# Rework of the last attention phase's tail, the split placement of the last routing chunk, and the split constant load in the first phase

A Trainium2 kernel in raw Bass, reviewed for correctness before it was run.

## The reference

~~~python
import numpy as np
import jax
import jax.numpy as jnp
def _softmax(x, axis=-1):
    return jax.nn.softmax(x, axis=axis)
def _gelu(x):
    return jax.nn.gelu(x, approximate=True)
def _silu(x):
    return jax.nn.silu(x)
def _sigmoid(x):
    return jax.nn.sigmoid(x)
def _layernorm(x, axis=-1, eps=1e-05):
    m = jnp.mean(x, axis=axis, keepdims=True)
    v = jnp.var(x, axis=axis, keepdims=True)
    return (x - m) / jnp.sqrt(v + eps)
def _scatter_add(tgt, idx, src, axis=0):
    return tgt.at[idx].add(src)
def _segment_sum(src, seg, n):
    return jax.ops.segment_sum(src, seg, n)
kernel_name = 'mk_macaron_d1_jaxref_r8_068b1b'
def setup_inputs(seed: int=0):
    np.random.seed(seed)
    _w = jnp.asarray
    def _L0_attn_setup():
        import jax, jax.numpy as jnp
        import numpy as np
        HEADS = 16
        PHI = (1.0 + np.sqrt(5.0)) / 2.0
        def phi_bias(L):
            pos = jnp.arange(L, dtype=jnp.float32) * PHI % 1.0
            dist = jnp.abs(pos[:, None] - pos[None, :])
            return jnp.log(jnp.exp(-dist) + 1e-08)
        key = jax.random.key(seed)
        k1, k2, k3, k4 = jax.random.split(key, 4)
        B, L, D = (2, 256, 128)
        x = jax.random.normal(k1, (B, L, D), dtype=jnp.float32)
        w_qkv = jax.random.normal(k2, (D, 3 * D), dtype=jnp.float32) * D ** (-0.5)
        w_proj = jax.random.normal(k3, (D, D), dtype=jnp.float32) * D ** (-0.5)
        b_proj = jax.random.normal(k4, (D,), dtype=jnp.float32) * 0.01
        return {'x': x, 'w_qkv': w_qkv, 'w_proj': w_proj, 'b_proj': b_proj}
    _L0_attn_in = _L0_attn_setup()
    def _L0_ffn_setup():
        import jax, jax.numpy as jnp
        import numpy as np
        DIM = 128
        HIDDEN = 512
        E = 8
        B, S = (2, 512)
        key = jax.random.key(seed)
        ks = jax.random.split(key, 8)
        sd = 1.0 / np.sqrt(DIM)
        sh = 1.0 / np.sqrt(HIDDEN)
        return {'x': jax.random.normal(ks[0], (B, S, DIM), dtype=jnp.float32), 'router_w': jax.random.uniform(ks[1], (DIM, E), jnp.float32, -sd, sd), 'router_b': jax.random.uniform(ks[2], (E,), jnp.float32, -sd, sd), 'w1': jax.random.uniform(ks[3], (E, DIM, 2 * HIDDEN), jnp.float32, -sd, sd), 'b1': jax.random.uniform(ks[4], (E, 2 * HIDDEN), jnp.float32, -sd, sd), 'w2': jax.random.uniform(ks[5], (E, HIDDEN, DIM), jnp.float32, -sh, sh), 'b2': jax.random.uniform(ks[6], (E, DIM), jnp.float32, -sh, sh)}
    _L0_ffn_in = _L0_ffn_setup()
    _d = {'L0_attn_x': _L0_attn_in['x'], 'L0_attn_w_qkv': _L0_attn_in['w_qkv'], 'L0_attn_w_proj': _L0_attn_in['w_proj'], 'L0_attn_b_proj': _L0_attn_in['b_proj'], 'L0_ffn_router_w': _L0_ffn_in['router_w'], 'L0_ffn_router_b': _L0_ffn_in['router_b'], 'L0_ffn_w1': _L0_ffn_in['w1'], 'L0_ffn_b1': _L0_ffn_in['b1'], 'L0_ffn_w2': _L0_ffn_in['w2'], 'L0_ffn_b2': _L0_ffn_in['b2']}
    _x0 = _d['L0_attn_x']
    _d['L0_attn_x'] = jax.random.normal(jax.random.fold_in(jax.random.key(seed), 1), (4, 1024, 128), dtype=_x0.dtype)
    del _x0
    return _d
def reference(L0_attn_x, L0_attn_w_qkv, L0_attn_w_proj, L0_attn_b_proj, L0_ffn_router_w, L0_ffn_router_b, L0_ffn_w1, L0_ffn_b1, L0_ffn_w2, L0_ffn_b2):
    def _L0_attn_ref(x, w_qkv, w_proj, b_proj):
        import jax, jax.numpy as jnp
        import numpy as np
        HEADS = 16
        PHI = (1.0 + np.sqrt(5.0)) / 2.0
        def phi_bias(L):
            pos = jnp.arange(L, dtype=jnp.float32) * PHI % 1.0
            dist = jnp.abs(pos[:, None] - pos[None, :])
            return jnp.log(jnp.exp(-dist) + 1e-08)
        B, L, D = x.shape
        H = HEADS
        Dh = D // H
        scale = Dh ** (-0.5)
        qkv = (x @ w_qkv).reshape(B, L, 3, H, Dh)
        q = jnp.transpose(qkv[:, :, 0], (0, 2, 1, 3))
        k = jnp.transpose(qkv[:, :, 1], (0, 2, 1, 3))
        v = jnp.transpose(qkv[:, :, 2], (0, 2, 1, 3))
        attn = jnp.einsum('bhid,bhjd->bhij', q, k) * scale
        attn = attn + phi_bias(L)[None, None]
        attn = jax.nn.softmax(attn, axis=-1)
        out = jnp.einsum('bhij,bhjd->bhid', attn, v)
        out = jnp.transpose(out, (0, 2, 1, 3)).reshape(B, L, D)
        return out @ w_proj + b_proj
    def _L0_ffn_ref(x, router_w, router_b, w1, b1, w2, b2):
        import jax, jax.numpy as jnp
        import numpy as np
        DIM = 128
        HIDDEN = 512
        E = 8
        B, S = (2, 512)
        logits = jnp.einsum('bsd,de->bse', x, router_w) + router_b
        probs = jax.nn.softmax(logits, axis=-1)
        top1 = jnp.argmax(probs, axis=-1)
        out = jnp.zeros_like(x)
        for i in range(E):
            h = jnp.einsum('bsd,df->bsf', x, w1[i]) + b1[i]
            a, g = jnp.split(h, 2, axis=-1)
            y = jnp.einsum('bsh,hd->bsd', a * jax.nn.sigmoid(g), w2[i]) + b2[i]
            out = out + jnp.where((top1 == i)[..., None], y, 0.0)
        return out
    x = L0_attn_x
    x = x + 0.5 * _L0_ffn_ref(_layernorm(x, axis=-1), L0_ffn_router_w, L0_ffn_router_b, L0_ffn_w1, L0_ffn_b1, L0_ffn_w2, L0_ffn_b2)
    x = x + _L0_attn_ref(_layernorm(x, axis=-1), L0_attn_w_qkv, L0_attn_w_proj, L0_attn_b_proj)
    x = x + 0.5 * _L0_ffn_ref(_layernorm(x, axis=-1), L0_ffn_router_w, L0_ffn_router_b, L0_ffn_w1, L0_ffn_b1, L0_ffn_w2, L0_ffn_b2)
    return x
_drawn_inputs = setup_inputs
def setup_inputs(seed=0):
    import zlib
    import numpy as np
    out = dict(_drawn_inputs(seed))
    spreads = {}
    factors = {'L0_attn_b_proj': 3.85, 'L0_ffn_b1': 3.219}
    for name, (base, spread) in spreads.items():
        noise = np.random.default_rng([zlib.crc32(name.encode()), seed]).standard_normal(out[name].shape)
        drawn = base * np.exp(spread * noise) if base else spread * noise
        out[name] = jnp.asarray(drawn.astype(out[name].dtype))
    for name, factor in factors.items():
        out[name] = (out[name] * factor).astype(out[name].dtype)
    return out
~~~

## The kernel before

This version passed the check below.

Parts that the change does not touch are left out, as marked.

~~~python
from contextlib import ExitStack
import concourse.bass as bass
from concourse import mybir
P = 128
D = 128
B, L = 4, 1024
NTOK = B * L
NT = NTOK // P
HEADS, DH = 16, 8
NHEAD = B * HEADS
E, HID = 8, 512
ET = NT + E - 1
MAGIC = float(3 << 29)
MAGIC2 = float(3 << 30)
MIDDLE = NTOK // 2
CT = 8
CHUNKS = NT // CT
OFFS = 2 * P
KCOLS = NTOK // OFFS
EMPTY = P
ROW = 2 * D
W1 = 2 * HID + 2 * HID // P
KT = L // P
HALF = 512
QUART = 256
VW = DH + 1
COMBO = 9 * DH
BIAS0, BIASN = COMBO, 6 * KT
MAX0 = BIAS0 + BIASN
TROWS = MAX0 + 2
SLOTS = 5
PARTS = "mhl", "hml"
STORES = 4
SROWS = 4 * DH
DIMSTEP = HEADS * 2 * L
SLOTSTEP = DH * DIMSTEP
BATCHSTEP = SLOTS * SLOTSTEP
PBLK = L
AHEAD = 5
LEAD = 2
RUNUP = 5
XBUF = 4
NBUF = 4
LN_EPS = 1e-5
ALU = mybir.AluOpType
ACT = mybir.ActivationFunctionType
AX = mybir.AxisListType
# ... lines 48 to 51 left out
C_ID, C_TRI, C_ONE, C_IOTA, C_CARRY, C_TILE = 0, 128, 256, 384, 392, 464
C_DUMP = C_TILE + ET
C_MASK = C_DUMP + 1
C_SLOT = C_MASK + E
C_DIAG = C_SLOT + 2 * ET
C_END = C_DIAG + KT * P
M_OFF, M_COL, M_VAL = 0, OFFS * 2, OFFS * 2 + KCOLS * CT
M_END = M_VAL + NT
class Mem:
    def __init__(self, nc, ctx):
        self.nc, self.ctx = nc, ctx
    def sb(self, name, shape, dt=F32):
        return self.ctx.enter_context(self.nc.sbuf_tensor(name, shape, dt))
    def ps(self, name, shape, dt=F32):
        return self.ctx.enter_context(self.nc.psum_tensor(name, shape, dt))
    def sem(self, name):
        return self.ctx.enter_context(self.nc.semaphore(name))
def store_rows(eng, d, g, n):
    to = d.stored[g.turn][0:NTOK].rearrange("(p t) r -> p t r", p=P)
    eng.dma_start(to[:, 4 * n:4 * n + 4, :], g.xn[:, 4 * n:4 * n + 4, :]).then_inc(g.s_put, 16)
def load_first_layer(sp, d, g, e):
    sp.dma_start(g.w1[:, e * W1:(e + 1) * W1], d.w1[:, e * W1:(e + 1) * W1]).then_inc(g.s_w, 16)
def load_second_layer(sp, d, g, e):
    sp.dma_start(g.w2[:, e * HID:(e + 1) * HID], d.w2[:, e * HID:(e + 1) * HID]).then_inc(g.s_w, 16)
def store_empty(eng, d, g):
    eng.dma_start(d.stored[g.turn][NTOK:, :], d.padding).then_inc(g.s_put, 16)
def load_rows(pool, d, g, i):
    pool.indirect_dma_start(
        out=g.xs[:, i % XBUF, :], out_offset=None, in_=d.stored[g.turn],
        in_offset=bass.IndirectOffsetOnAxis(ap=g.idx[:, i:i + 1], axis=0)).then_inc(g.s_xs[i % XBUF], 16)
def load_first_rows(pool, d, g):
    pool.wait_ge(g.s_put, 16 * (NT // 4 + 1))
# ... lines 84 to 96 left out
class Router:
# ... lines 98 to 147 left out
    def row(self, c):
        s = c % 2
        return self.v.tensor_tensor(self.row_[:, s], self.hot_[:, s, :, 1:CT + 1].rearrange("p e j -> p j e"),
                                    self.psL[c % len(self.psL)][:, CT * E:2 * CT * E].rearrange("p (j e) -> p j e", e=E), ALU.mult)
    def rank(self, c):
        return self.v.tensor_reduce(self.rank_[:, c % 2], self.row_[:, c % 2], AX.X, ALU.add)
    def near(self, c):
        return self.v.tensor_scalar(self.near_[:, c % 2], self.rank_[:, c % 2], -float(OFFS - 1) / 2, MAGIC2,
                                    ALU.add, ALU.add)
    def split(self, c):
        s = c % 2
        self.v.tensor_scalar(self.col_[:, s], self.near_[:, s], -MAGIC2, None, ALU.add)
        return self.v.scalar_tensor_tensor(out=self.off_[:, s], in0=self.near_[:, s], scalar=-MAGIC2,
                                           in1=self.rank_[:, s], op0=ALU.add, op1=ALU.subtract)
    def one_column(self, c):
        s = c % 2
        return self.v.tensor_tensor(self.onek[:, s],
                                    self.g.marks[:, M_COL:M_COL + KCOLS * CT].rearrange("p (k j) -> p k j", j=CT),
                                    self.col_[:, s].unsqueeze(1).to_broadcast([P, KCOLS, CT]), ALU.is_equal)
    def name(self, c):
        s = c % 2
        value = self.g.marks[:, M_VAL + c * CT:M_VAL + (c + 1) * CT]
        return self.v.tensor_tensor(self.named[:, s], self.onek[:, s],
                                    value.unsqueeze(1).to_broadcast([P, KCOLS, CT]), ALU.mult)
    def mark_rows(self, c):
        s = c % 2
        pairs = [P, CT // 2, OFFS, 2]
        return self.v.tensor_tensor(self.hot_off[:, s],
                                    self.g.marks[:, M_OFF:M_OFF + OFFS * 2].rearrange("p (o b) -> p o b", b=2)
                                    .unsqueeze(1).to_broadcast(pairs),
                                    self.off_[:, s].rearrange("p (a b) -> p a b", b=2).unsqueeze(2)
                                    .to_broadcast(pairs), ALU.is_equal)
    def mark_columns(self, c):
        s = c % 2
        return self.v.tensor_tensor(self.hot_col[:, s],
                                    self.named[:, s].unsqueeze(2).to_broadcast([P, KCOLS, E, CT]),
                                    self.hot16_[:, s].unsqueeze(1).to_broadcast([P, KCOLS, E, CT]), ALU.mult)
def use_group(nc, pe, r, xT, n):
    s, at = n // 2 % len(r.psL), n % 2 * 4 * E
    for j in range(4):
        last = nc.tensor.matmul(r.psL[s][:, at + j * E:at + (j + 1) * E], xT[:, n % 2, j * D:(j + 1) * D],
                                r.g.wr[:], start=True, stop=True)
    return last
def rank_chunk(nc, pe, r, c):
    s, at = c % 2, CT * E
    out = r.psL[c % len(r.psL)][:, at:at + CT * E].rearrange("p (j e) -> p j e", e=E)
    nc.tensor.matmul(out, r.g.const[:, C_TRI:C_TRI + P],
                     r.hot_[:, s, :, 1:CT + 1].rearrange("p e j -> p j e"), start=True, stop=False)
    return nc.tensor.matmul(out, r.g.const[:, C_ONE:C_ONE + P],
                            r.upto[:, s, :, 0:CT].rearrange("p e j -> p j e"), start=False, stop=True)
def count_tokens(nc, pe, r, p):
    last = nc.tensor.matmul(p.counts[:, 0:E], r.g.const[:, C_ONE:C_ONE + P], r.upto[:, (CHUNKS - 1) % 2, :, CT],
                            start=True, stop=True)
    last.then_inc(p.s_cnt, 1)
def enter_chunk(nc, pe, r, c):
    pe.wait_ge(r.s_hot, c + 1)
    for j in range(CT):
        last = nc.tensor.matmul(r.table, r.hot_col[:, c % 2, :, :, j].rearrange("p k e -> p (k e)"),
                                r.hot_off[:, c % 2, j // 2, :, j % 2], start=(c == 0 and j == 0),
                                stop=(c == CHUNKS - 1 and j == CT - 1), skip_group_check=True)
    last.then_inc(r.s_in, 1)
def copy_table(nc, act, r):
    act.wait_ge(r.s_in, CHUNKS)
    nc.scalar.copy(r.copy[:], r.table).then_inc(r.s_copy, 1)
def pick_tokens(nc, pe, p, r, ids):
    pe.wait_ge(r.s_copy, 1)
    pe.wait_ge(p.s_slot, 1)
# ... lines 215 to 257 left out
def phase_first(nc, d, g):
    groups = NT // 4
    with ExitStack() as ctx:
# ... lines 261 to 263 left out
        def sb(name, shape, dt=F32):
            return m.sb(f"{name}_first", shape, dt)
        def banks(name, count):
            return [m.ps(f"{name}{s}_first", [P, HALF]) for s in range(count)]
        stats, mv = sb("stats", [P, CHUNKS, CT, 6]), sb("mv", [P, CHUNKS, CT, 2])
        var, std, rstd, less = (sb(n, [P, CHUNKS, CT]) for n in ("var", "std", "rstd", "less"))
        xT = sb("xT", [P, 2, HALF])
        psT, psL = banks("psT", 2), banks("psL", CHUNKS)
        psI = m.ps("psI_first", [P, HALF])
        s_var, s_std, s_rs, s_xn, s_xa, s_tp, s_xT, s_used = (
            sem(n) for n in ("var", "std", "rs", "xn", "xa", "tp", "xT", "used"))
        s_upto, s_rank, s_small, s_marks = (sem(n) for n in ("upto", "rank", "small", "marks"))
        xn, xt = g.xn, g.xt
        s_src = {n: sem(f"src{n}") for n in (0, 1, 2, 4, 6)}
        router = Router(nc, m, "first", g, psL, psI[:, 0:OFFS])
        plan = Plan(m, "first", m.ps("psC_first", [P, HALF]))
        warm = sb("warm", [1, 1])
        ids = psT[0][:, 0:ET]
        block = ctx.enter_context(nc.Block(no_gpsimd_drain=True))
        def live(c):
            return 0 <= c < CHUNKS
        def load_x(eng, n, count):
            eng.dma_start(xt[:, 4 * n:4 * (n + count), :],
                          d.x[:, n * HALF:(n + count) * HALF].rearrange("p (j d) -> p j d", d=D))\
                .then_inc(s_src[n], 16)
        @block.sync
        def _(sp):
            load_x(sp, 0, 1)
            load_x(sp, 1, 1)
            sp.dma_start(g.const[:, 0:C_DIAG], d.const[:, 0:C_DIAG]).then_inc(s_small, 16)
            load_x(sp, 2, 2)
            load_x(sp, 6, 2)
            sp.dma_start(g.marks[:], d.marks).then_inc(s_marks, 16)
            store_empty(sp, d, g)
            for n in range(groups):
                load_first_layer(sp, d, g, n)
                load_second_layer(sp, d, g, n)
                if n == 0:
                    sp.wait_ge(s_xn, 1)
# ... lines 303 to 310 left out
        def _(dve):
            def statistics(c, lo=0, hi=CT):
                for j in range(lo, hi):
                    nc.vector.bn_stats(stats[:, c, j, :], xt[:, CT * c + j, :])
            def aggregate(c, lo=0, hi=CT):
                for j in range(lo, hi):
                    nc.vector.bn_aggr(mv[:, c, j, :], stats[:, c, j, :])
            def variance(c, lo=0, hi=CT):
                nc.vector.tensor_scalar(var[:, c, lo:hi], mv[:, c, lo:hi, 1], LN_EPS, None, ALU.add)\
                    .then_inc(s_var, 1)
            def inverse(c, count, lo=0, hi=CT):
                dve.wait_ge(s_std, count)
                nc.vector.reciprocal(rstd[:, c, lo:hi], std[:, c, lo:hi])
                dve.drain()
                nc.vector.scalar_tensor_tensor(out=less[:, c, lo:hi], in0=mv[:, c, lo:hi, 0], scalar=-1.0,
                                               in1=rstd[:, c, lo:hi], op0=ALU.mult, op1=ALU.mult).then_inc(s_rs, 1)
            def normalise_first():
                for j in range(4):
# ... lines 329 to 345 left out
            for c in (1, 2):
# ... lines 347 to 352 left out
                if c == 1:
                    inverse(1, 3)
            dve.wait_ge(s_small, 3 * 16)
            for t in range(0, CHUNKS + 1):
                choose, place = live(t), live(t - 1)
# ... lines 358 to 360 left out
                if place:
                    dve.wait_ge(s_rank, t)
                    router.row(t - 1)
                dve.drain()
# ... lines 365 to 379 left out
                if choose:
                    router.number(t)
                if place:
                    router.split(t - 1)
                if t == 0:
                    aggregate(3)
                dve.drain()
                if choose:
                    router.pick(t)
                if place:
                    if t == 1:
                        dve.wait_ge(s_marks, 16)
                    router.one_column(t - 1)
                if t == 0:
                    variance(3)
                dve.drain()
                if choose:
                    router.hot(t)
                    router.carry(t)
# ... lines 399 to 402 left out
                if choose:
                    router.scan(t).then_inc(s_upto, 1)
                if t == 1:
                    inverse(3, 5)
                if place:
                    if t >= 3:
                        dve.wait_ge(router.s_in, t - 2)
                    router.mark_rows(t - 1)
                    router.mark_columns(t - 1).then_inc(router.s_hot, 1)
                dve.drain()
            plan_tiles(nc, dve, g, plan, ids)
            ready_first_tile(nc, dve, g)
        @block.tensor
        def _(pe):
            pe.wait_ge(s_small, 3 * 16)
            def turn(n):
                if n == 0:
                    pe.wait_ge(s_xn, 1)
                else:
                    pe.wait_ge(s_xa, n)
                if n >= 2:
                    pe.wait_ge(s_xT, n - 1)
                for j in range(4):
                    last = nc.tensor.transpose(psT[n % 2][:, j * D:(j + 1) * D], xn[:, 4 * n + j, 0:D], g.ident)
                last.then_inc(s_tp, 1)
            def use(n):
                pe.wait_ge(s_xT, n + 1)
                use_group(nc, pe, router, xT, n).then_inc(s_used, 1)
            def logits(c):
                for n in (2 * c, 2 * c + 1):
                    turn(n)
                for n in (2 * c, 2 * c + 1):
                    use(n)
            def rank(c):
                pe.wait_ge(s_upto, c + 1)
                rank_chunk(nc, pe, router, c).then_inc(s_rank, 1)
            logits(0)
            logits(1)
# ... lines 441 to 454 left out
        def _(act):
            act.dma_start(g.wr[:], d.router_w).then_inc(s_small, 16)
            act.dma_start(g.br[:], d.router_b.partition_broadcast(P)).then_inc(s_small, 16)
            load_x(act, 4, 2)
            def normalise(n):
# ... lines 460 to 465 left out
            def turned(n):
# ... lines 467 to 469 left out
                nc.scalar.copy(xT[:, n % 2, :], psT[n % 2][:]).then_inc(s_xT, 1)
            def root_of(c, count, lo=0, hi=CT):
                act.wait_ge(s_var, count)
                nc.scalar.activation(std[:, c, lo:hi], var[:, c, lo:hi], ACT.Sqrt).then_inc(s_std, 1)
            root_of(0, 1, 0, 4)
            root_of(0, 2, 4, 8)
# ... lines 476 to 491 left out
def phase_attend(nc, d, g):
    groups = NT // 4
    with ExitStack() as ctx:
# ... lines 495 to 505 left out
        ORDER = [0, 4, 1, 5, 2]
# ... lines 507 to 549 left out
        def _(dve):
            nc.vector.tensor_scalar(minus[:], g.ident, -1.0, None, ALU.mult).then_inc(s_prep, 1)
            nc.vector.tensor_scalar(g.wqkv[:, 0:D], g.wqkv[:, 0:D], float(DH) ** -0.5, None, ALU.mult)\
                .then_inc(s_prep, 1)
# ... lines 554 to 685 left out
def phase_experts(nc, d, g, tag):
    to = d.results[tag]
    with ExitStack() as ctx:
# ... lines 689 to 700 left out
        S = {n: m.sem(f"s_{n}{tag}") for n in
# ... lines 702 to 704 left out
        T = ET
# ... lines 706 to 713 left out
        def _(sp):
            if tag == "a":
                sp.dma_start(g.const[:, C_DIAG:], d.const[:, C_DIAG:]).then_inc(g.s_later, 16)
                sp.dma_start(g.wqkv[:], d.w_qkv).then_inc(g.s_later, 16)
                sp.dma_start(g.wproj[:], d.w_proj).then_inc(g.s_later, 16)
# ... lines 719 to 740 left out
        def _(pe):
            pe.wait_ge(g.s_w, 16 * (2 * E + 1))
            def step(i, r, at, q):
                s = r % 2
                if live(at, 0):
# ... lines 746 to 774 left out
        def _(dve):
            def expert(i):
                return dve.value_load(g.eid[0:1, bass.ds(i, 1)], min_val=0, max_val=E - 1)
            def step(i, r, at, q):
                s = r % 2
                if live(at, -1):
# ... lines 781 to 814 left out
        def _(act):
            def step(i, r, at, q):
                s = r % 2
                if live(at, 0):
# ... lines 819 to 824 left out
                                                    psG[s][:, c * P:(c + 1) * P], ACT.Sigmoid,
                                                    bias=w1s[:, s, b:b + 1])
                    last.then_inc(S["sig"], 1)
                if live(at, -1):
                    act.wait_ge(S["xt"], i + 2)
                    if later(at, -1, 2):
                        act.wait_ge(S["h"], 2 * i)
                    nc.scalar.copy(xsT[:, 1 - s, :], psX[:, 0:P]).then_inc(S["xsT"], 1)
            steps(act, step)
def load_den(sp, d, g, b):
    sums = d.sums.rearrange("(b h) e t -> b h e t", h=HEADS)
    sp.dma_start(g.den[:, b % 2, :], sums[b, :, DH, :].rearrange("h (k q) -> h k q", q=P))\
        .then_inc(g.s_den_in[b], 16)
def load_num(sp, d, g, b):
    sums = d.sums.rearrange("(b h) e t -> b h e t", h=HEADS)
    sp.dma_start(g.num[:, b % 2, :], sums[b, :, 0:DH, :]).then_inc(g.s_num_in[b], 16)
def store_rec(sp, d, g, b):
    sp.wait_ge(g.s_rec, b + 1)
    to = bass.AP(tensor=d.rec.tensor, offset=b * (HEADS * L), ap=[[P, P], [1, P]])
    sp.dma_start(to, g.rec[:, b % 2, :]).then_inc(g.s_rec_out[b], 16)
def load_rec(sp, d, g, b):
    sp.wait_ge(g.s_rec_out[b], 16)
    each = bass.AP(tensor=d.rec.tensor, offset=b * (HEADS * L), ap=[[L, HEADS], [0, DH], [1, L]])
    sp.dma_start(g.each[:, b % 2, :], each).then_inc(g.s_each[b], 16)
def store_parts(eng, d, g, n, z):
    for slot, parts in (((0, "mhl"), (3, "h")), ((0, "hml"), (3, "hm")))[z]:
# ... lines 851 to 853 left out
        to = bass.AP(tensor=d.qk.tensor,
                     offset=n // 2 * BATCHSTEP + slot * SLOTSTEP + z * L + n % 2 * HALF,
                     ap=[[2 * L, P], [SLOTSTEP, len(parts)], [1, HALF]])
        eng.dma_start(to, src).then_inc(g.s_out[n // 2], 16)
def load_max_parts(sp, d, g, head, batch, b):
    at = head * (2 * L) + batch * (BATCHSTEP - DIMSTEP)
    for u in range(4):
        q, k = u // 2 * HALF, L + u % 2 * HALF
        src = bass.AP(tensor=d.qk.tensor, offset=at + q, ap=[[DIMSTEP, SROWS], [k - q, 2], [1, HALF]])
        sp.dma_start(g.maxop[b][32 * u:32 * u + SROWS, :, :], src).then_inc(g.s_mop[b], 16)
def load_parts(sp, d, g, head, batch, b):
    at = head * (2 * L) + batch * (BATCHSTEP - DIMSTEP)
# ... lines 866 to 869 left out
def phase_attention_last(nc, d, g):
    with ExitStack() as ctx:
# ... lines 872 to 913 left out
        N = NHEAD
        ORDER = [0, 4, 1, 5, 2, 6, 3, 7]
        TURN = 16 * NBUF
        BANK = [n % 3 for n in range(TURN - 1)] + [1]
        BANK_AGE = [min(a for a in range(1, TURN) if BANK[n - a] == BANK[n]) for n in range(TURN)]
        def steps(eng, step, lo, hi):
            for i in range(lo, NBUF):
                step(i, i, i, 0)
# ... lines 922 to 944 left out
        def _(sp):
            def step(i, r, at, q):
                if at == N - 4:
                    for s in range(2):
                        sp.wait_ge(s_os[s], 32 * (3 * HEADS // 4))
                    for b in range(2):
                        load_den(sp, d, g, b)
                        load_num(sp, d, g, b)
                if live(at, 2) and later(at, 0, 0):
                    if later(at, 2, NBUF):
                        sp.wait_ge(s_t, 16 * (i - 1))
                    load_parts(sp, d, g, i + 2, batch(q, r, 2), (r + 2) % NBUF)
                if r % 2 == 1 and live(at, -2):
                    s = (r - 3) // 2 % 2
                    sp.wait_ge(s_ev, 2 * q + (r - 1) // 2)
                    for side in range(2):
                        to = bass.AP(tensor=d.sums.tensor, offset=(i - 3 + side) * (32 * L),
                                     ap=[[QUART, 4], [L, 32], [1, QUART]])
                        sp.dma_start(to, osum[s][:, side * QUART:(side + 1) * QUART]).then_inc(s_os[s], 16)
                if live(at, 1):
                    b = (r + 1) % NBUF
                    sp.wait_ge(s_mt, i + 2)
                    for u in range(4):
                        sp.dma_start(qop[b][MAX0:TROWS, :].rearrange("a (t q) -> a t q", q=P)
                                     [:, :, 32 * u:32 * u + 32],
                                     mrow[(r + 1) % 2][32 * u:32 * u + 2 * KT, :]).then_inc(s_mr[b], 16)
                if live(at, 4) and later(at, 0, 0):
                    sp.wait_ge(s_s, 8 * (i + 1))
                    load_max_parts(sp, d, g, i + 4, batch(q, r, 4), r % NBUF)
                if at == -1:
                    load_parts(sp, d, g, 1, 0, 1)
                    load_max_parts(sp, d, g, 3, 0, 3)
                if at == 1:
                    for b in range(1, B):
                        sp.wait_ge(g.s_out[b], 32 * STORES)
                if at == 2:
                    store_empty(sp, d, g)
                if at == N:
                    sp.wait_ge(s_pv, N - 1)
                    for e in range(4):
                        load_first_layer(sp, d, g, e)
                if at == N - 4:
                    for b in range(2):
                        store_rec(sp, d, g, b)
                    load_den(sp, d, g, 2)
                    for b in range(2):
                        load_rec(sp, d, g, b)
                if at == N - 3:
                    store_rec(sp, d, g, 2)
                    sp.wait_ge(s_aT, 2)
                    load_num(sp, d, g, 2)
                    load_rec(sp, d, g, 2)
            load_parts(sp, d, g, 0, 0, 0)
            load_max_parts(sp, d, g, 2, 0, 2)
            steps(sp, step, -3, N + 2)
            sp.wait_ge(s_diag, 2 * N)
            sp.dma_start(pickhead, d.pickhead).then_inc(s_pick, 16)
            for s in range(2):
                sp.wait_ge(s_os[s], 16 * (N // 2))
            load_den(sp, d, g, 3)
            sp.wait_ge(s_aT, 4)
            load_num(sp, d, g, 3)
            for n in range(groups):
                if n >= 4:
                    load_first_layer(sp, d, g, n)
                load_second_layer(sp, d, g, n)
                wait_normalised(sp, n)
                store_rows(sp, d, g, n)
            sp.dma_start(g.b2, d.b2.partition_broadcast(P)).then_inc(g.s_w, 16)
        @block.tensor
        def _(pe):
            pe.wait_ge(s_init, 16 * 2 * NBUF)
            def step(i, r, at, q):
                def weigh(kt):
                    b = r % NBUF
                    for half in range(2):
# ... lines 1021 to 1025 left out
                        if later(at, 0, 1) or n >= BANK_AGE[turn]:
                            pe.wait_ge(s_exp, 16 * i + n + 1 - BANK_AGE[turn])
                        for c in range(4):
                            lo = kt * P + 32 * c
# ... lines 1030 to 1046 left out
                def gather(p):
# ... lines 1048 to 1053 left out
                    if p in (0, 2):
                        pe.wait_ge(s_diag, 2 * i - 1 + p // 2)
                        pe.wait_ge(s_exp, 16 * i - 8 + 8 * (p // 2))
                    side = (r + 1) % 2 * QUART
# ... lines 1058 to 1065 left out
                for p in range(4):
# ... lines 1067 to 1075 left out
                    if at is not None:
                        between(at, p)
            def project(n):
                if n < groups - 2:
                    pe.wait_ge(s_aT, n + 1)
                else:
                    pe.wait_ge(s_aT_last, n - (groups - 2) + 1)
# ... lines 1083 to 1089 left out
                last.then_inc(s_o, 1)
            def turn(n):
                wait_normalised(pe, n)
                if n >= 1:
# ... lines 1094 to 1097 left out
            def use(n):
# ... lines 1099 to 1103 left out
                use_group(nc, pe, router, xT, n).then_inc(s_used, 1)
            def rank(c):
                pe.wait_ge(s_upto, c + 1)
                rank_chunk(nc, pe, router, c).then_inc(s_rank, 1)
            def between(at, p):
                if (at, p) == (N - 3, 3):
# ... lines 1110 to 1114 left out
                if (at, p) == (N - 2, 3):
                    project(3)
                if (at, p) == (N - 1, 0):
                    turn(0)
                if (at, p) == (N - 1, 2):
                    use(0)
                    turn(1)
                if (at, p) == (N, 0):
                    use(1)
                if (at, p) == (N, 1):
                    project(4)
                if (at, p) == (N, 2):
                    turn(2)
                if (at, p) == (N, 3):
                    project(5)
            def spread(n):
                s = n % 2
                if n == groups - 2:
                    pe.wait_ge(g.s_rec, B)
                    pe.wait_ge(s_pick, 16)
                    pe.wait_ge(s_exp, 16 * N)
                for j in range(4):
                    k = 4 * s + j
                    last = nc.tensor.matmul(psD[s][:, j * P:(j + 1) * P], pickhead[:, k * P:(k + 1) * P],
                                            g.rec[:, (B - 1) % 2, :], start=True, stop=True)
                last.then_inc(s_spread, 1)
            steps(pe, step, -2, N + 1)
            use(2)
            turn(3)
            use(3)
            rank(0)
            turn(4)
            rank(1)
            turn(5)
            use(4)
            use(5)
            spread(6)
            spread(7)
            project(6)
            project(7)
            pe.wait_ge(s_ev, N // 2)
            enter_chunk(nc, pe, router, 0)
            turn(6)
            turn(7)
            rank(2)
            use(6)
            use(7)
            enter_chunk(nc, pe, router, 1)
            rank(3)
            count_tokens(nc, pe, router, plan)
            enter_chunk(nc, pe, router, 2)
            enter_chunk(nc, pe, router, 3)
            pick_tokens(nc, pe, plan, router, ids)
            run_up(nc, pe, g, router)
        @block.vector
        def _(dve):
            nc.vector.memset(psV[:], 0.0).then_inc(s_one, 1)
            for s in range(2):
                nc.vector.memset(vst[s][:, :, DH:VW], 1.0).then_inc(s_one, 1)
            for s in range(2):
                nc.vector.memset(mpart[s][:, 2:4, :], 0.0).then_inc(s_one, 1)
            def step(i, r, at, q):
                for n in range(KT):
                    if at == N - 4 and n in (3, 5):
# ... lines 1179 to 1187 left out
                            .then_inc(s_mt, 1)
                    if live(at, 2) and (at != -2 or n >= AHEAD):
                        qt = ORDER[n]
                        dve.wait_ge(s_s, 8 * (i + 2) + n + 1)
                        if n == 0 and later(at, 2, 2):
                            dve.wait_ge(s_mp, i + 1)
                        nc.vector.tensor_reduce(nmax[r % 2][:, qt:qt + 1], psS[n % 2][:], AX.XY, ALU.max,
                                                negate=True).then_inc(s_max, 1)
            def reciprocals(b):
                dve.wait_ge(g.s_den_in[b], 16)
                if b >= 2:
                    dve.wait_ge(g.s_rec_out[b - 2], 16)
                nc.vector.reciprocal(g.rec[:, b % 2, :], g.den[:, b % 2, :]).then_inc(g.s_rec, 1)
            def divide_last(n):
                if n % 2 == 0:
                    dve.wait_ge(g.s_num_in[B - 1], 16)
                dve.wait_ge(s_o, n - 1)
                dve.wait_ge(s_spread, n % 2 + 1)
                nc.vector.tensor_tensor(aT[:, n % 2, :], g.num[:, (B - 1) % 2, n % 2 * HALF:(n % 2 + 1) * HALF],
                                        psD[n % 2][:], ALU.mult).then_inc(s_aT_last, 1)
            def new_x(n):
                dve.wait_ge(s_o, n + 1)
                nc.vector.tensor_tensor(
                    xt[:, 4 * n:4 * n + 4, :], psO[n % 2].rearrange("p (j d) -> p j d", d=D),
                    xt[:, 4 * n:4 * n + 4, :], ALU.add).then_inc(s_x, 1)
            def statistics(n):
                for j in range(4):
                    nc.vector.bn_stats(stats[:, n // 2 % 2, n % 2 * 4 + j, :], xt[:, 4 * n + j, :])
            def aggregate(c):
                for j in range(CT):
                    nc.vector.bn_aggr(mv[:, c % 2, j, :], stats[:, c % 2, j, :])
            def variance(c):
                return nc.vector.tensor_scalar(var[:, c % 2, :], mv[:, c % 2, :, 1], LN_EPS, None, ALU.add)
            def inverse(c):
                s = c % 2
                dve.wait_ge(s_std, c - 1)
                nc.vector.reciprocal(rstd[:, s, :], std[:, s, :])
                dve.drain()
                nc.vector.scalar_tensor_tensor(out=less[:, s, :], in0=mv[:, s, :, 0], scalar=-1.0,
                                               in1=rstd[:, s, :], op0=ALU.mult, op1=ALU.mult).then_inc(s_rs, 1)
            def normalise(n):
                s = n // 2 % 2
# ... lines 1230 to 1263 left out
            def route(choose=None, place=None, fresh=None):
                if choose is not None:
                    dve.wait_ge(s_used, 2 * choose + 2)
                    router.logits(choose)
                if place is not None:
                    dve.wait_ge(s_rank, place + 1)
                    router.row(place).then_inc(s_read, 1)
                if fresh is not None:
# ... lines 1272 to 1285 left out
                    new_x(2 * fresh + 1)
                dve.drain()
                if choose is not None:
                    router.number(choose)
                if place is not None:
                    router.split(place)
                if fresh is not None:
                    statistics(2 * fresh + 1)
                dve.drain()
                if choose is not None:
                    router.pick(choose)
                if place is not None:
                    router.one_column(place)
                if fresh is not None:
                    aggregate(fresh)
                dve.drain()
                if choose is not None:
                    router.hot(choose)
                    router.carry(choose)
# ... lines 1305 to 1307 left out
                if fresh is not None:
                    variance(fresh).then_inc(s_var, 1)
                dve.drain()
                if choose is not None:
                    router.scan(choose).then_inc(s_upto, 1)
                if place is not None:
                    if place >= 2:
                        dve.wait_ge(router.s_in, place - 1)
                    router.mark_rows(place)
                    router.mark_columns(place).then_inc(router.s_hot, 1)
                dve.drain()
            steps(dve, step, -2, N - 1)
            prepare_early(0)
            prepare_early(1)
            route(choose=0, fresh=2)
            inverse(2)
            route(choose=1, place=0)
            reciprocals(B - 1)
            route(choose=2)
            divide_last(6)
            divide_last(7)
            route(place=1, fresh=3)
            inverse(3)
            normalise(6)
            route(place=2)
            route(choose=3)
            route(place=3)
            plan_tiles(nc, dve, g, plan, ids)
            ready_first_tile(nc, dve, g)
        @block.scalar
        def _(act):
            def step(i, r, at, q):
                for n in range(16):
                    if live(at, 0):
                        act.wait_ge(s_t, 16 * i + n + 1)
# ... lines 1343 to 1351 left out
                    if n == 0 and r % 2 == 1 and live(at, -2):
                        act.wait_ge(s_pv, i - 1)
                        s = (r - 3) // 2 % 2
                        if later(at, -3, 4):
                            act.wait_ge(s_os[s], 32 * (q + (r - 3) // 4))
                        nc.scalar.copy(osum[s][:], psV[:]).then_inc(s_ev, 1)
                    if at is not None and n % 4 == 3:
                        between(at, n // 4)
# ... lines 1360 to 1372 left out
            def root_of(c):
                act.wait_ge(s_var, c - 1)
                nc.scalar.activation(std[:, c % 2, :], var[:, c % 2, :], ACT.Sqrt).then_inc(s_std, 1)
            def normalise(n):
# ... lines 1377 to 1403 left out
        def _(pool):
# ... lines 1405 to 1407 left out
            diag = g.const[:, C_DIAG:C_DIAG + KT * P].rearrange("p (k q) -> p k q", q=P)
            def step(i, r, at, q):
                if live(at, 1):
                    mp, nm = mpart[(r + 1) % 2], nmax[(r + 1) % 2]
# ... lines 1412 to 1419 left out
                if live(at, 0):
                    if not live(at, 1):
                        pool.wait_ge(s_pv, i - 1)
                    nc.gpsimd.tensor_copy(
                        vst[r % 2][:, :, 0:DH].unsqueeze(1),
                        g.v[:, bass.ds(i, 1), :, :]).then_inc(s_vst, 1)
                    for h in range(2):
                        pool.wait_ge(s_exp, 16 * i + 8 * (h + 1))
                        dst = diag_blocks(prob[r % 2], h)
                        nc.gpsimd.tensor_tensor(dst, dst, diag[:, 4 * h:4 * h + 4, :],
                                                ALU.mult).then_inc(s_diag, 1)
                        if at is not None:
                            ahead(at, h)
# ... lines 1433 to 1448 left out
            def divide(n):
                b, c = n // 2, slice(n % 2 * HALF, (n % 2 + 1) * HALF)
                if n % 2 == 0:
                    pool.wait_ge(g.s_num_in[b], 16)
                    pool.wait_ge(g.s_each[b], 16)
                if n >= 2:
# ... lines 1455 to 1461 left out
def build(nc, ins, out):
# ... lines 1463 to 1465 left out
    d.stored = {turn: nc.dram_tensor(f"stored_{turn}", (NTOK + EMPTY, ROW), F32,
                                     kind="Internal").ap() for turn in "ab"}
    d.y = nc.dram_tensor("results", (NTOK, D), F32, kind="Internal").ap()
    d.results = {"a": d.y, "b": out}
    d.sums = nc.dram_tensor("weighted_sums", (NHEAD, 32, L), F32, kind="Internal").ap()
    d.rec = nc.dram_tensor("reciprocals", (B, HEADS, L), F32, kind="Internal").ap()
    d.qk = nc.dram_tensor("qk_parts", (B, SLOTS, DH, HEADS, 2, L), BF16, kind="Internal").ap()
# ... lines 1473 to 1527 left out
def kernel(L0_attn_x, L0_attn_w_qkv, L0_attn_w_proj, L0_attn_b_proj, L0_ffn_router_w, L0_ffn_router_b,
# ... lines 1529 to 1567 left out
    const[:, C_CARRY:C_CARRY + (CT + 1) * E] = np.tile([0.0] + [1.0] * CT, E)
# ... lines 1569 to 1601 left out
    ins = [nc.dram_tensor(n, a.shape, mybir.dt.from_np(a.dtype), kind="ExternalInput").ap()
           for n, a in arrays.items()]
    out = nc.dram_tensor("out_x", (NTOK, D), F32, kind="ExternalOutput").ap()
# ... lines 1605 to 1611 left out
~~~

## The change

The change shortens the serial stretches where routing begins and where attention hands over to the experts. In the first phase the identity arrives in its own small DMA so that transposes can start sooner. The last routing chunk is marked in two halves, so the tensor engine can enter the first half while the second is being made. In the last attention phase, the final batch's denominators and numerators are loaded in pieces, with the last two heads' denominators taken straight from `osum`, and the tensor and vector queues are reordered so the final division runs earlier.

~~~diff
--- before.py
+++ after.py
@@ -168,21 +168,34 @@
         s = c % 2
         value = self.g.marks[:, M_VAL + c * CT:M_VAL + (c + 1) * CT]
         return self.v.tensor_tensor(self.named[:, s], self.onek[:, s],
                                     value.unsqueeze(1).to_broadcast([P, KCOLS, CT]), ALU.mult)
-    def mark_rows(self, c):
+    def mark_rows(self, c, lo=0, hi=CT):
         s = c % 2
-        pairs = [P, CT // 2, OFFS, 2]
-        return self.v.tensor_tensor(self.hot_off[:, s],
+        pairs = [P, (hi - lo) // 2, OFFS, 2]
+        return self.v.tensor_tensor(self.hot_off[:, s, lo // 2:hi // 2],
                                     self.g.marks[:, M_OFF:M_OFF + OFFS * 2].rearrange("p (o b) -> p o b", b=2)
                                     .unsqueeze(1).to_broadcast(pairs),
-                                    self.off_[:, s].rearrange("p (a b) -> p a b", b=2).unsqueeze(2)
+                                    self.off_[:, s, lo:hi].rearrange("p (a b) -> p a b", b=2).unsqueeze(2)
                                     .to_broadcast(pairs), ALU.is_equal)
-    def mark_columns(self, c):
+    def mark_columns(self, c, lo=0, hi=CT):
         s = c % 2
-        return self.v.tensor_tensor(self.hot_col[:, s],
-                                    self.named[:, s].unsqueeze(2).to_broadcast([P, KCOLS, E, CT]),
-                                    self.hot16_[:, s].unsqueeze(1).to_broadcast([P, KCOLS, E, CT]), ALU.mult)
+        part = [P, KCOLS, E, hi - lo]
+        return self.v.tensor_tensor(self.hot_col[:, s, :, :, lo:hi],
+                                    self.named[:, s, :, lo:hi].unsqueeze(2).to_broadcast(part),
+                                    self.hot16_[:, s, :, lo:hi].unsqueeze(1).to_broadcast(part), ALU.mult)
+    def place_last(self, dve, c):
+        h = CT // 2
+        dve.wait_ge(self.s_in, c - 1)
+        self.one_column(c)
+        self.mark_rows(c, 0, h)
+        dve.drain()
+        self.name(c)
+        self.mark_rows(c, h, CT)
+        dve.drain()
+        self.mark_columns(c, 0, h).then_inc(self.s_hot, 1)
+        self.mark_columns(c, h, CT).then_inc(self.s_hot, 1)
+        dve.drain()
 def use_group(nc, pe, r, xT, n):
     s, at = n // 2 % len(r.psL), n % 2 * 4 * E
     for j in range(4):
         last = nc.tensor.matmul(r.psL[s][:, at + j * E:at + (j + 1) * E], xT[:, n % 2, j * D:(j + 1) * D],
@@ -201,8 +214,10 @@
     last.then_inc(p.s_cnt, 1)
 def enter_chunk(nc, pe, r, c):
     pe.wait_ge(r.s_hot, c + 1)
     for j in range(CT):
+        if c == CHUNKS - 1 and j == CT // 2:
+            pe.wait_ge(r.s_hot, c + 2)
         last = nc.tensor.matmul(r.table, r.hot_col[:, c % 2, :, :, j].rearrange("p k e -> p (k e)"),
                                 r.hot_off[:, c % 2, j // 2, :, j % 2], start=(c == 0 and j == 0),
                                 stop=(c == CHUNKS - 1 and j == CT - 1), skip_group_check=True)
     last.then_inc(r.s_in, 1)
@@ -271,9 +286,9 @@
         psT, psL = banks("psT", 2), banks("psL", CHUNKS)
         psI = m.ps("psI_first", [P, HALF])
         s_var, s_std, s_rs, s_xn, s_xa, s_tp, s_xT, s_used = (
             sem(n) for n in ("var", "std", "rs", "xn", "xa", "tp", "xT", "used"))
-        s_upto, s_rank, s_small, s_marks = (sem(n) for n in ("upto", "rank", "small", "marks"))
+        s_upto, s_rank, s_small, s_marks, s_ident = (sem(n) for n in ("upto", "rank", "small", "marks", "ident"))
         xn, xt = g.xn, g.xt
         s_src = {n: sem(f"src{n}") for n in (0, 1, 2, 4, 6)}
         router = Router(nc, m, "first", g, psL, psI[:, 0:OFFS])
         plan = Plan(m, "first", m.ps("psC_first", [P, HALF]))
@@ -288,10 +303,11 @@
                 .then_inc(s_src[n], 16)
         @block.sync
         def _(sp):
             load_x(sp, 0, 1)
+            sp.dma_start(g.const[:, 0:C_TRI], d.const[:, 0:C_TRI]).then_inc(s_ident, 16)
             load_x(sp, 1, 1)
-            sp.dma_start(g.const[:, 0:C_DIAG], d.const[:, 0:C_DIAG]).then_inc(s_small, 16)
+            sp.dma_start(g.const[:, C_TRI:C_DIAG], d.const[:, C_TRI:C_DIAG]).then_inc(s_small, 16)
             load_x(sp, 2, 2)
             load_x(sp, 6, 2)
             sp.dma_start(g.marks[:], d.marks).then_inc(s_marks, 16)
             store_empty(sp, d, g)
@@ -385,8 +401,11 @@
                     aggregate(3)
                 dve.drain()
                 if choose:
                     router.pick(t)
+                if t == CHUNKS:
+                    router.place_last(dve, t - 1)
+                    break
                 if place:
                     if t == 1:
                         dve.wait_ge(s_marks, 16)
                     router.one_column(t - 1)
@@ -413,11 +432,11 @@
             plan_tiles(nc, dve, g, plan, ids)
             ready_first_tile(nc, dve, g)
         @block.tensor
         def _(pe):
-            pe.wait_ge(s_small, 3 * 16)
             def turn(n):
                 if n == 0:
+                    pe.wait_ge(s_ident, 16)
                     pe.wait_ge(s_xn, 1)
                 else:
                     pe.wait_ge(s_xa, n)
                 if n >= 2:
@@ -425,8 +444,10 @@
                 for j in range(4):
                     last = nc.tensor.transpose(psT[n % 2][:, j * D:(j + 1) * D], xn[:, 4 * n + j, 0:D], g.ident)
                 last.then_inc(s_tp, 1)
             def use(n):
+                if n == 0:
+                    pe.wait_ge(s_small, 3 * 16)
                 pe.wait_ge(s_xT, n + 1)
                 use_group(nc, pe, router, xT, n).then_inc(s_used, 1)
             def logits(c):
                 for n in (2 * c, 2 * c + 1):
@@ -830,15 +851,22 @@
                     if later(at, -1, 2):
                         act.wait_ge(S["h"], 2 * i)
                     nc.scalar.copy(xsT[:, 1 - s, :], psX[:, 0:P]).then_inc(S["xsT"], 1)
             steps(act, step)
-def load_den(sp, d, g, b):
+def load_den(sp, d, g, b, count=HEADS):
     sums = d.sums.rearrange("(b h) e t -> b h e t", h=HEADS)
-    sp.dma_start(g.den[:, b % 2, :], sums[b, :, DH, :].rearrange("h (k q) -> h k q", q=P))\
+    sp.dma_start(g.den[0:count * KT, b % 2, :], sums[b, 0:count, DH, :].rearrange("h (k q) -> h k q", q=P))\
         .then_inc(g.s_den_in[b], 16)
-def load_num(sp, d, g, b):
+def load_last_den(sp, g, osum, side):
+    full = osum[:]
+    step = full.ap[0][0]
+    src = bass.AP(tensor=full.tensor, offset=full.offset + DH * step + side * QUART,
+                  ap=[[32 * step, 4], [P, 2], [1, P]])
+    lo = (HEADS - 2 + side) * KT
+    sp.dma_start(g.den[lo:lo + KT, (B - 1) % 2, :], src).then_inc(g.s_den_in[B - 1], 16)
+def load_num(sp, d, g, b, lo=0, hi=HEADS):
     sums = d.sums.rearrange("(b h) e t -> b h e t", h=HEADS)
-    sp.dma_start(g.num[:, b % 2, :], sums[b, :, 0:DH, :]).then_inc(g.s_num_in[b], 16)
+    sp.dma_start(g.num[lo * DH:hi * DH, b % 2, :], sums[b, lo:hi, 0:DH, :]).then_inc(g.s_num_in[b], 16)
 def store_rec(sp, d, g, b):
     sp.wait_ge(g.s_rec, b + 1)
     to = bass.AP(tensor=d.rec.tensor, offset=b * (HEADS * L), ap=[[P, P], [1, P]])
     sp.dma_start(to, g.rec[:, b % 2, :]).then_inc(g.s_rec_out[b], 16)
@@ -956,8 +984,11 @@
                     load_parts(sp, d, g, i + 2, batch(q, r, 2), (r + 2) % NBUF)
                 if r % 2 == 1 and live(at, -2):
                     s = (r - 3) // 2 % 2
                     sp.wait_ge(s_ev, 2 * q + (r - 1) // 2)
+                    if at == N + 1:
+                        for side in range(2):
+                            load_last_den(sp, g, osum[s], side)
                     for side in range(2):
                         to = bass.AP(tensor=d.sums.tensor, offset=(i - 3 + side) * (32 * L),
                                      ap=[[QUART, 4], [L, 32], [1, QUART]])
                         sp.dma_start(to, osum[s][:, side * QUART:(side + 1) * QUART]).then_inc(s_os[s], 16)
@@ -979,11 +1010,18 @@
                         sp.wait_ge(g.s_out[b], 32 * STORES)
                 if at == 2:
                     store_empty(sp, d, g)
                 if at == N:
+                    for s in range(2):
+                        sp.wait_ge(s_os[s], 32 * (N // 4 - s))
+                    load_den(sp, d, g, B - 1, HEADS - 2)
+                    sp.wait_ge(s_aT, 4)
+                    load_num(sp, d, g, B - 1, 0, HEADS - 2)
                     sp.wait_ge(s_pv, N - 1)
-                    for e in range(4):
+                    for e in range(2):
                         load_first_layer(sp, d, g, e)
+                    sp.wait_ge(s_diag, 2 * N)
+                    sp.dma_start(pickhead, d.pickhead).then_inc(s_pick, 16)
                 if at == N - 4:
                     for b in range(2):
                         store_rec(sp, d, g, b)
                     load_den(sp, d, g, 2)
@@ -996,15 +1034,12 @@
                     load_rec(sp, d, g, 2)
             load_parts(sp, d, g, 0, 0, 0)
             load_max_parts(sp, d, g, 2, 0, 2)
             steps(sp, step, -3, N + 2)
-            sp.wait_ge(s_diag, 2 * N)
-            sp.dma_start(pickhead, d.pickhead).then_inc(s_pick, 16)
-            for s in range(2):
-                sp.wait_ge(s_os[s], 16 * (N // 2))
-            load_den(sp, d, g, 3)
-            sp.wait_ge(s_aT, 4)
-            load_num(sp, d, g, 3)
+            sp.wait_ge(s_os[1], 16 * (N // 2))
+            load_num(sp, d, g, B - 1, HEADS - 2, HEADS)
+            for e in (2, 3):
+                load_first_layer(sp, d, g, e)
             for n in range(groups):
                 if n >= 4:
                     load_first_layer(sp, d, g, n)
                 load_second_layer(sp, d, g, n)
@@ -1120,14 +1155,8 @@
                     use(0)
                     turn(1)
                 if (at, p) == (N, 0):
                     use(1)
-                if (at, p) == (N, 1):
-                    project(4)
-                if (at, p) == (N, 2):
-                    turn(2)
-                if (at, p) == (N, 3):
-                    project(5)
             def spread(n):
                 s = n % 2
                 if n == groups - 2:
                     pe.wait_ge(g.s_rec, B)
@@ -1138,28 +1167,31 @@
                     last = nc.tensor.matmul(psD[s][:, j * P:(j + 1) * P], pickhead[:, k * P:(k + 1) * P],
                                             g.rec[:, (B - 1) % 2, :], start=True, stop=True)
                 last.then_inc(s_spread, 1)
             steps(pe, step, -2, N + 1)
+            project(4)
+            project(5)
+            turn(2)
+            rank(0)
+            turn(3)
             use(2)
-            turn(3)
+            spread(6)
+            spread(7)
             use(3)
-            rank(0)
+            project(6)
+            project(7)
             turn(4)
-            rank(1)
             turn(5)
             use(4)
             use(5)
-            spread(6)
-            spread(7)
-            project(6)
-            project(7)
+            rank(1)
             pe.wait_ge(s_ev, N // 2)
             enter_chunk(nc, pe, router, 0)
             turn(6)
             turn(7)
-            rank(2)
             use(6)
             use(7)
+            rank(2)
             enter_chunk(nc, pe, router, 1)
             rank(3)
             count_tokens(nc, pe, router, plan)
             enter_chunk(nc, pe, router, 2)
@@ -1193,15 +1225,15 @@
                             dve.wait_ge(s_mp, i + 1)
                         nc.vector.tensor_reduce(nmax[r % 2][:, qt:qt + 1], psS[n % 2][:], AX.XY, ALU.max,
                                                 negate=True).then_inc(s_max, 1)
             def reciprocals(b):
-                dve.wait_ge(g.s_den_in[b], 16)
+                dve.wait_ge(g.s_den_in[b], 16 if b < B - 1 else 3 * 16)
                 if b >= 2:
                     dve.wait_ge(g.s_rec_out[b - 2], 16)
                 nc.vector.reciprocal(g.rec[:, b % 2, :], g.den[:, b % 2, :]).then_inc(g.s_rec, 1)
             def divide_last(n):
                 if n % 2 == 0:
-                    dve.wait_ge(g.s_num_in[B - 1], 16)
+                    dve.wait_ge(g.s_num_in[B - 1], 2 * 16)
                 dve.wait_ge(s_o, n - 1)
                 dve.wait_ge(s_spread, n % 2 + 1)
                 nc.vector.tensor_tensor(aT[:, n % 2, :], g.num[:, (B - 1) % 2, n % 2 * HALF:(n % 2 + 1) * HALF],
                                         psD[n % 2][:], ALU.mult).then_inc(s_aT_last, 1)
@@ -1291,8 +1323,11 @@
                     router.split(place)
                 if fresh is not None:
                     statistics(2 * fresh + 1)
                 dve.drain()
+                if place == CHUNKS - 1:
+                    router.place_last(dve, place)
+                    return
                 if choose is not None:
                     router.pick(choose)
                 if place is not None:
                     router.one_column(place)
@@ -1318,20 +1353,27 @@
                 dve.drain()
             steps(dve, step, -2, N - 1)
             prepare_early(0)
             prepare_early(1)
-            route(choose=0, fresh=2)
-            inverse(2)
-            route(choose=1, place=0)
+            route(choose=0)
+            new_x(4)
+            dve.drain()
+            statistics(4)
+            new_x(5)
             reciprocals(B - 1)
-            route(choose=2)
+            statistics(5)
+            dve.drain()
+            aggregate(2)
+            dve.drain()
+            variance(2).then_inc(s_var, 1)
             divide_last(6)
             divide_last(7)
-            route(place=1, fresh=3)
+            inverse(2)
+            route(choose=1, place=0, fresh=3)
             inverse(3)
             normalise(6)
-            route(place=2)
-            route(choose=3)
+            route(choose=2, place=1)
+            route(choose=3, place=2)
             route(place=3)
             plan_tiles(nc, dve, g, plan, ids)
             ready_first_tile(nc, dve, g)
         @block.scalar
~~~

## The check

The check is the build for the chip, then a run in the instruction-level simulator with its race detector on. The run must end, and the outputs must be finite and agree with the reference within bounds. The ways it can end:

A. it passes
B. a data race: two accesses to the same memory (SBUF, PSUM or DRAM) that nothing orders, a PSUM bank conflict among them
C. a semaphore race: a wait that different increments can meet, or an increment or clear that is not ordered with a wait and can change what the wait sees
D. deadlock or hang: instructions wait on each other for ever, whether the build finds the cycle, the simulator stops, or the run times out
E. NaN or inf turns up in an output or on the way
F. wrong values: finite, but they differ from the reference by more than the check allows
G. a read of memory that was never written or still holds another tile's data, or an access out of bounds
H. the build refuses the kernel: no space, an operand or instruction that the hardware rules do not allow, or a check of the builder such as low-precision accumulation
I. the chip stops the program with an error

## The review, before the run

**Half-chunk marking: safe.**
- `place_last` waits `s_in >= c - 1`, which is 2. That frees `hot_off` and `hot_col` slot 1 from `enter_chunk(1)`.
- `split` is drained before `place_last` starts. `one_column` to `name`, and `name` to `mark_columns`, each have a drain between them.
- `s_hot` ends at 5. `enter_chunk(3)` waits for 4, then for 5 before j = 4.
- The second `mark_columns` writes j 4–7 while the PE reads j 0–3, so the elements are disjoint, though interleaved.
- The patterns keep three free dimensions.

**Constant split: safe.**
- `s_small` still totals 48 from const, `wr` and `br`.
- The first transpose waits on `s_ident`. `use(0)` waits for 48 before `wr` is read, and every `rank` follows it.

**Denominators and numerators: safe.**
- With N = 64, pair 31 is issued at step 65, where r = 65 and s = 1. At step N, `s_os[0]` can reach 512 and `s_os[1]` can reach 480. These are exactly the values waited for, and they cover heads 0–13.
- `load_last_den` starts at partition 8 with a step of 32 rows over four quarters, then 2×128. This gives k = 2·quarter + half, and rows 112–127 are the right destination.
- `s_den_in[3]` totals 48 and `s_num_in[3]` totals 32, matching the waits.
- Slot 1 of `den` is free because `store_rec(1)` waited on `s_rec`. Slot 1 of `num` is free after `s_aT >= 4`.
- `pickhead` keeps its `s_diag` wait.

**Deadlock: no cycle in the shown code.**
- `reciprocals(3)` needs the last evacuation, then `spread(6)` and `spread(7)`, `divide_last`, and `project(6)` and `project(7)`.
- Those projections precede `route(choose=1, place=0, fresh=3)`, which needs `s_o` = 8, `s_used` = 4 and `s_rank` = 1. All of these are issued earlier on the PE.
- `rank(1)` then needs `s_upto` = 2 from that route. Later routes alternate consistently with `use`, `rank` and `enter_chunk`.
- The unseen ACT order leaves a small risk if `root_of(2)` comes before the last evacuation.

**PSUM reuse: partly unseen.**
- `use(4)` now precedes `rank(1)`, so protecting `psL` relies on an omitted `s_read` wait.
- `spread` now comes before `use(3)`, which is a hazard if `psD` shares a bank with the transpose output.

**Least trusted place: the vector queue after `route(choose=0)`.** It runs `new_x(4)`, `dve.drain()`, `statistics(4)`, `new_x(5)`, `reciprocals(B - 1)`, `statistics(5)`, `dve.drain()`.

- `new_x(5)` writes `xt[:, 20:24, :]`, and `statistics(5)` reads the same bytes with `bn_stats`. Only `reciprocals` lies between them; there is no drain.
- Its waits are on `s_den_in[3]` and `s_rec_out[1]`. The first comes from SP after `s_os`, `s_aT` and `s_ev`; the second is an older store. Neither depends on `new_x(5)`'s `s_x` increment, because `project(5)` comes after the steps that feed the last evacuation.
- The old `route` had `new_x(2 * fresh + 1)`, then `dve.drain()`, then `statistics(2 * fresh + 1)`. That drain was lost when the work was unrolled by hand.
- The Trainium skill's VectorE page says program order does not make a same-engine read-after-write safe. It reports that one intervening operation removed the stale read in measurement, so silicon might still give right numbers.
- A race detector asks for an ordering edge. This code's habit agrees: `inverse` drains after one `reciprocal`, `place_last` drains despite an intervening `mark_rows`, and the new tail drains between `statistics(5)` and `aggregate(2)`.

The other new dependent steps are ordered. `aggregate(2)` to `variance(2)` has a drain, and `inverse(2)` waits on `s_std`.

Numerics are otherwise unchanged.

A 0.26, B 0.61, C 0.02, D 0.05, E 0.01, F 0.02, G 0.01, H 0.01, I 0.01

Forecast: B

## The result

The version failed with a data race.

~~~text
RaceCondition: Single-core race (core 0)
READ(rows) without proper synchronization with prior op WRITE(rows) which is DVE instruction #1243, but this READ is only synchronized with DVE instructions through #1238.
Prior Instruction I-8570 : DVE TensorTensor wait:S[s_o_last]>=6 out=[dt.float32@rows_set+5248:[[8192, 128], [256, 4], [1, 128]]] in=[dt.float32@psS0_set+512:[[1024, 128], [1, 512]], dt.float32@rows_set+5248:[[8192, 128], [256, 4], [1, 128]]] op=AluOpType.add  update:S[s_x_last]++1
Current Instruction I-8574 : DVE BNStats out=[dt.float32@stats_last_set+24:[[96, 128], [1, 6]]] in=[dt.float32@rows_set+5248:[[8192, 128], [1, 128]]] 
~~~

## The repair

A later version passed the same check. Against the failing version:

~~~diff
--- before.py
+++ after.py
@@ -1354,18 +1354,19 @@
             steps(dve, step, -2, N - 1)
             prepare_early(0)
             prepare_early(1)
             route(choose=0)
             new_x(4)
             dve.drain()
             statistics(4)
             new_x(5)
             reciprocals(B - 1)
+            dve.drain()
             statistics(5)
             dve.drain()
             aggregate(2)
             dve.drain()
             variance(2).then_inc(s_var, 1)
             divide_last(6)
             divide_last(7)
             inverse(2)
             route(choose=1, place=0, fresh=3)
~~~

## Why

**The fault.** The vector queue was unrolled by hand after `route(choose=0)`. In the failing version it reads `new_x(4)`, `dve.drain()`, `statistics(4)`, `new_x(5)`, `reciprocals(B - 1)`, `statistics(5)`, `dve.drain()`. `new_x(5)` writes `xt[:, 20:24, :]` and `statistics(5)` reads the same tiles with `bn_stats`. No drain, and no wait that depends on `new_x(5)`, stands between them.

**The message names this pair.**
- The write carries `wait:S[s_o_last]>=6`. In `new_x`, the wait is `dve.wait_ge(s_o, n + 1)`, so n = 5.
- Its output starts at 5248 in `rows`, with 256 elements from one token row to the next. 5248 = 20·256 + 128, which is tile 20 in the second half of the row, the first tile of `xt[:, 4 * n:4 * n + 4, :]` for n = 5.
- The read is a `BNStats` from the same offset, 128 elements long. Its output offset in `stats` is 24. Each entry holds 6 values, so this is entry 4 of slot 0. `stats[:, n // 2 % 2, n % 2 * 4 + j, :]` gives that entry for n = 5, j = 0.

The read is therefore the first `bn_stats` of `statistics(5)`.

**The ordering gap.** The write is DVE instruction #1243, and the read is ordered only through #1238. The five steps between fit the four `bn_stats` of `statistics(4)` followed by `new_x(5)`. The last ordering point is then the drain before `statistics(4)`.

`reciprocals(B - 1)` brings two waits, on `g.s_den_in[b]` and `g.s_rec_out[b - 2]`. Neither carries an edge from `new_x(5)`. The last two of the three denominator loads come from SP after the last evacuation of `psV`, which does not wait for `new_x(5)`, while `new_x(5)` needs `project(5)`, which the PE issues after its steps. The other wait is for the store of an earlier batch. Waiting for another engine does not order the queue's own earlier write unless what is waited for itself depends on that write.

In the version before, the same work ran inside `route(choose=0, fresh=2)`. There `new_x(2 * fresh + 1)` is followed by `dve.drain()`, and `statistics(2 * fresh + 1)` comes after that. The unrolling kept `new_x(5)` before `statistics(5)` and lost this drain.

**The repair.** One `dve.drain()` is added between `reciprocals(B - 1)` and `statistics(5)`. The `bn_stats` then start only after `new_x(5)` and the reciprocal have finished. This restores the ordering that `route` had, so it cures the fault and does more than silence the check. The diff holds nothing else, and the later version passed the same check. The half-chunk marking, the split loads and the reordered tensor queue stayed as they were, so none of them caused the failure.

**Not settled.** A drain placed directly after `new_x(5)` should order the pair equally well (not run). The message stops at the first `bn_stats`. The other three read tiles 21 to 23 from the same write and were equally unordered. The simulator's output values without the drain are not shown.

## On a chip

Harm on a chip is possible but not shown. The Trainium skill's VectorE page says program order does not make a same-engine read-after-write safe, yet it also reports that one intervening Vector operation removed the stale read in the cases measured, and here a reciprocal intervenes. Those cases were not this pair of instructions, so correct values would rest on timing that the code does not guarantee.

## The review in hindsight

The review was right and named the exact pair. The deciding step was to compare the unrolled sequence with the old `route` and note that "That drain was lost when the work was unrolled by hand." It also checked the only other possible source of order, the two waits in `reciprocals`, and showed that neither depends on `new_x(5)`.

It also kept the race detector apart from silicon. The page's remark that one intervening operation hides the stale read could have led to a forecast of a pass. The review instead weighed the code's own habit: `inverse` drains after one `reciprocal`, and `place_last` drains despite an intervening `mark_rows`.

The doubts it left open, about `psL` and `psD` reuse and about the unseen ACT order, were not borne out. The repaired version keeps those orders and passed. No real flaw in the reasoning shows.

## What to carry to other kernels

When a staged routine with drains between its stages is unrolled or reordered, list each write with its later read on the same engine and find the drain or wait that now stands between them. An unrelated instruction in the gap is not an ordering edge. A wait can count only if the increment it waits for cannot happen before the write in question has completed, so trace the wait back to its source.
